# A change to a kernel

A Trainium2 kernel in Tile for eight cores. Each change is traced through the code before it is run; then its result is given, and at the end why.

## The reference

~~~python
import numpy as np
import jax
import jax.numpy as jnp
def _softmax(x, axis=-1):
    return jax.nn.softmax(x, axis=axis)
def _gelu(x):
    return jax.nn.gelu(x, approximate=True)
def _silu(x):
    return jax.nn.silu(x)
def _sigmoid(x):
    return jax.nn.sigmoid(x)
def _layernorm(x, axis=-1, eps=1e-05):
    m = jnp.mean(x, axis=axis, keepdims=True)
    v = jnp.var(x, axis=axis, keepdims=True)
    return (x - m) / jnp.sqrt(v + eps)
def _scatter_add(tgt, idx, src, axis=0):
    return tgt.at[idx].add(src)
def _segment_sum(src, seg, n):
    return jax.ops.segment_sum(src, seg, n)
kernel_name = 'mk_rec_standalone_d1_rec_r8_a2f685'
def setup_float32(seed: int=0):
    np.random.seed(seed)
    _w = jnp.asarray
    def _rec_inputs():
        import jax
        import jax.numpy as jnp
        _rk = jax.random.key(0)
        r_entity_idxs = jax.random.bernoulli(jax.random.fold_in(_rk, 1), 0.5, (1024, 12500)).astype(jnp.float32)
        return r_entity_idxs
    r_entity_idxs = _rec_inputs()
    def _L0_rec_setup():
        import jax, jax.numpy as jnp
        import numpy as np
        BATCH = 256
        N_ENTITIES = 12500
        LATENT = 128
        key = jax.random.key(0)
        k1, k2 = jax.random.split(key)
        entity_idxs = jax.random.randint(k1, (BATCH, N_ENTITIES), 0, 2).astype(jnp.float32)
        W = jax.random.normal(k2, (LATENT, N_ENTITIES), dtype=jnp.float32) * (1.0 / np.sqrt(N_ENTITIES))
        return {'entity_idxs': entity_idxs, 'W': W}
    _L0_rec_all = _L0_rec_setup()
    _L0_rec_in = {k: v for k, v in _L0_rec_all.items() if k in ('W',)}
    del _L0_rec_all
    return {'r_entity_idxs': r_entity_idxs, 'L0_rec_W': _L0_rec_in['W']}
def reference_float32(r_entity_idxs, L0_rec_W):
    import jax
    import jax.numpy as jnp
    def _L0_rec_ref(entity_idxs, W):
        import jax, jax.numpy as jnp
        import numpy as np
        BATCH = 256
        N_ENTITIES = 12500
        LATENT = 128
        entities = jnp.einsum('be,le->bl', entity_idxs, W)
        s = jnp.sum(entity_idxs, axis=1)
        s_safe = jnp.where(s != 0, s, 1.0)
        scale = jnp.where(s != 0, 1.0 / s_safe, 1.0)
        return entities * scale[:, None]
    y = _L0_rec_ref(r_entity_idxs, L0_rec_W)
    return y
_drawn_inputs = setup_float32
def setup_float32(seed=0):
    import zlib
    import numpy as np
    out = dict(_drawn_inputs(seed))
    spreads = {}
    factors = {}
    for name, (base, spread) in spreads.items():
        noise = np.random.default_rng([zlib.crc32(name.encode()), seed]).standard_normal(out[name].shape)
        drawn = base * np.exp(spread * noise) if base else spread * noise
        out[name] = jnp.asarray(drawn.astype(out[name].dtype))
    for name, factor in factors.items():
        out[name] = (out[name] * factor).astype(out[name].dtype)
    return out
def setup_inputs():
    return {k: jnp.asarray(v).astype(jnp.bfloat16) for k, v in setup_float32(0).items()}
def reference(**inputs):
    out = reference_float32(**{k: v.astype(jnp.float32) for k, v in inputs.items()})
    return jax.tree.map(lambda v: v.astype(jnp.bfloat16), out)
~~~

## The kernel

This version passes the check below.

~~~python
import concourse.bass as bass
from concourse import mybir
from concourse.libnrt import ArmIdentity
from concourse.masks import make_identity
from concourse.replica_groups import get_dma_mask_from_physical
BF = mybir.dt.bfloat16
F32 = mybir.dt.float32
U32 = mybir.dt.uint32
ALU = mybir.AluOpType
P = 128
E = 12500
CE = 1536
G = CE // 4
NB = 8
CB = G // 64
REM0 = 8 * CE
REM = E - REM0
LOADS = [(0, 8), (8, 8), (16, 8), (24, 6), (30, 2)]
R1 = 5
R2 = NB - R1
GROUPS = [list(range(8))]
PE_, ACT_, POOL_, SP_, DVE_ = (
    mybir.EngineType.PE,
    mybir.EngineType.Activation,
    mybir.EngineType.Pool,
    mybir.EngineType.SP,
    mybir.EngineType.DVE,
)
def input_shard_spec():
    return {}
def kernel(tc, ins, outs):
    nc = tc.nc
    x, w, out = ins["r_entity_idxs"], ins["L0_rec_W"], outs[0]
    phys_of = {a.logical: a.pa for a in (ArmIdentity(k, n=128) for k in range(128))}
    def mask(src, dst):
        return get_dma_mask_from_physical(phys_of[src].phys, phys_of[dst].phys)
    def arrivals(dst):
        base = dst - dst % 8
        return sum(
            mask(s, dst).bit_count() for s in range(base, base + 8) if s != dst
        )
    with (
        tc.tile_pool(name="sb", bufs=1) as sb,
        tc.tile_pool(name="ps", bufs=1, space=bass.MemoryType.PSUM) as ps,
        tc.manual_schedule(engines={PE_, ACT_, DVE_, POOL_, SP_}),
    ):
        ident = sb.tile([P, P], BF, name="ident")
        junk = sb.tile([P, 512], BF, name="junk")
        wst = sb.tile([P, 4, G], BF, name="wst")
        wtr = sb.tile([P, CB, P], U32, name="wtr")
        wt1 = sb.tile([P, CB, 2, 129], BF, name="wt1")
        xst = [sb.tile([P, n, G], BF, name=f"xst{h0}") for h0, n in LOADS]
        def pieces(k):
            for t, (h0, n) in zip(xst, LOADS):
                a, b = max(h0, 4 * k), min(h0 + n, 4 * k + 4)
                if a < b:
                    yield t, a - h0, a - 4 * k, b - a
        xtr = [sb.tile([P, CB, P], U32, name=f"xtr{k}") for k in range(NB)]
        xl = sb.tile([P, 256], BF, name="xl")
        wl = sb.tile([P, 256], BF, name="wl")
        xlt = sb.tile([P, 2, P], BF, name="xlt")
        wlt = sb.tile([P, 2, 129], BF, name="wlt")
        part = [sb.tile([P, 130], BF, name=f"part{k}") for k in range(R1)]
        recv1 = sb.tile([P, 9, 130], BF, name="recv1")
        recv2 = sb.tile([P, R2, 9, 130], BF, name="recv2")
        ygat = sb.tile([P, R1, P], BF, name="ygat")
        y1 = sb.tile([P, P], BF, name="y1")
        y2 = sb.tile([P, R2, P], BF, name="y2")
        small = sb.tile([P, R2 + 1, 4], F32, name="small")
        part += [recv2[:, k, 7, :] for k in range(R2)]
        nc.vector.memset(junk[:].bitcast(F32), 0.0)
        nc.vector.memset(recv1[:].bitcast(F32), 0.0)
        nc.vector.memset(recv2[:].bitcast(F32), 0.0)
        nc.vector.memset(ygat[:].bitcast(F32), 0.0)
        for arm in tc.SwitchCoreId([SP_], n=128):
            r = arm.logical % 8
            c0 = r * CE
            lb = (r - 1) % 8
            def load(dst, src, rows, gs=range(4)):
                for g in gs:
                    nc.sync.dma_start(
                        out=dst[32 * g : 32 * g + 32, :, :],
                        in_=src[rows, c0 + g * G : c0 + (g + 1) * G].rearrange(
                            "(h i) e -> i h e", i=32
                        ),
                    )
            for j, (h0, n) in enumerate(LOADS):
                rows = slice(32 * h0, 32 * (h0 + n))
                if j == 0:
                    load(xst[j][:], x, rows, [0, 1])
                    load(wst[:], w, slice(0, P))
                    load(xst[j][:], x, rows, [2, 3])
                else:
                    load(xst[j][:], x, rows)
                if j == 1:
                    nc.sync.dma_start(out=xl[:], in_=x[lb * P : (lb + 1) * P, E - 256 : E])
                    nc.sync.dma_start(out=wl[:], in_=w[:, E - 256 : E])
        make_identity(nc, ident[:])
        nc.gpsimd.memset(wt1[:, :, :, 128:129], 1.0)
        nc.gpsimd.memset(wlt[:, :, 128:129], 1.0)
        warm = ps.tile([P, 512], F32, name="warm")
        def idle(n):
            for _ in range(n):
                nc.tensor.matmul(
                    warm[:], lhsT=junk[:, 0:128], rhs=junk[:], start=True, stop=True
                )
        idle(12)
        def turn(dst, src, c0, c1):
            nc.vector.transpose(
                out=dst[:, c0:c1, :].rearrange("p c (h i) -> p h c i", i=32),
                in_=src.bitcast(U32)[:, :, 32 * c0 : 32 * c1],
            )
        for c in range(0, CB, 2):
            turn(wtr[:], wst[:], c, c + 2)
            nc.scalar.copy(
                out=wt1[:, c : c + 2, :, 0:128].rearrange("p c t l -> p c l t"),
                in_=wtr[:, c : c + 2, :].bitcast(BF).rearrange("p c (l t) -> p c l t", t=2),
            )
        def evac(dst, acc):
            nc.scalar.copy(out=dst[:, 0:128], in_=acc[:, 0:128])
            nc.scalar.copy(out=dst.bitcast(F32)[:, 64:65], in_=acc[:, 128:129])
        def stage(k, acc, step):
            ps_ = list(pieces(k))
            for n, (t, a, b, m) in enumerate(ps_):
                st = step if n == len(ps_) - 1 else CB
                for c0 in range(0, CB, st):
                    turn(
                        xtr[k][:, :, 32 * b : 32 * (b + m)], t[:, a : a + m, :], c0, c0 + st
                    )
            xb = xtr[k][:].bitcast(BF).rearrange("p c (b t) -> p c t b", t=2)
            for c in range(CB):
                for t in range(2):
                    nc.tensor.matmul(
                        acc[:, 0:129],
                        lhsT=xb[:, c, t, :],
                        rhs=wt1[:, c, t, :],
                        start=(c == 0 and t == 0),
                        stop=(c == CB - 1 and t == 1),
                    )
            evac(part[k][:] if k < R1 else part[k], acc)
        def left():
            tp = ps.tile([P, 4, P], BF, name="tp")
            sizes = [128, REM - 128]
            o = 256 - REM
            for q, sz in enumerate(sizes):
                nc.tensor.transpose(tp[0:sz, q, :], xl[:, o + q * P : o + q * P + sz], ident[:])
                nc.tensor.transpose(
                    tp[0:sz, 2 + q, :], wl[:, o + q * P : o + q * P + sz], ident[:]
                )
            for q, sz in enumerate(sizes):
                nc.scalar.copy(out=xlt[0:sz, q, :], in_=tp[0:sz, q, :])
                nc.scalar.copy(out=wlt[0:sz, q, 0:128], in_=tp[0:sz, 2 + q, :])
            al = ps.tile([P, 512], F32, name="accl", tag="acc", bufs=2)
            for q, sz in enumerate(sizes):
                nc.tensor.matmul(
                    al[:, 0:129],
                    lhsT=xlt[0:sz, q, :],
                    rhs=wlt[0:sz, q, :],
                    start=q == 0,
                    stop=q == 1,
                )
            evac(recv1[:, 8, :], al)
            evac(recv2[:, R2 - 1, 8, :], al)
        def fold(acc, srcs, fresh):
            for j, s in enumerate(srcs):
                nc.tensor.matmul(
                    acc[:, 0:128],
                    lhsT=ident[:],
                    rhs=s,
                    start=fresh and j == 0,
                    stop=j == len(srcs) - 1,
                    skip_group_check=not fresh,
                )
        def divisor(sm, got):
            nc.vector.reduce_sum(
                out=sm[:, 0:1],
                in_=got.bitcast(F32)[:, :, 64:65].rearrange("p r o -> p (r o)"),
                axis=mybir.AxisListType.X,
            )
            nc.vector.scalar_tensor_tensor(
                out=sm[:, 1:2],
                in0=sm[:, 0:1],
                scalar=0.0,
                in1=sm[:, 0:1],
                op0=ALU.is_equal,
                op1=ALU.add,
            )
            nc.vector.reciprocal(out=sm[:, 2:3], in_=sm[:, 1:2])
        with tc.collective(
            replica_groups=GROUPS, shared_outs=[recv1[:], recv2[:], ygat[:]], sems=R2 + 3
        ) as cc:
            s1, s3, own, *s2 = cc.sems
            sent = [0] * 8
            def push(me, to, dst, src, sem):
                pa = phys_of[to]
                m = mask(me, to)
                sent[me % 8] += m.bit_count()
                cc.remote_dma(
                    dst,
                    src,
                    remote_sem=sem,
                    local_sem=own,
                    dma_engine_mask=m,
                    pid=pa.pnc,
                    routing_id=pa.rid,
                )
            acc = [
                ps.tile([P, 512], F32, name=f"acc{k}", tag="acc", bufs=2)
                if k < R1
                else ps.tile([P, 512], F32, name=f"acc{k}")
                for k in range(NB)
            ]
            for k in range(NB - 1):
                stage(k, acc[k], CB if k else 2)
                if k == 1:
                    left()
                idle(1)
            for arm in tc.SwitchCoreId([POOL_], n=128):
                me, r = arm.logical, arm.logical % 8
                sent[r] = 0
                for k in range(R1):
                    if r == k + 1:
                        nc.gpsimd.tensor_copy(recv1[:, r, :], part[k][:])
                    else:
                        push(me, me - r + k + 1, recv1[:, r, :], part[k][:], s1)
                if 1 <= r <= R1:
                    cc.wait_inc(s1, arrivals(me), acquire=[recv1[:, 0:8, :]])
            accr = ps.tile([P, 512], F32, name="accr")
            fold(accr, [recv1[:, j, 0:128] for j in (8, *range(8))], True)
            stage(NB - 1, acc[NB - 1], 2)
            divisor(small[:, R2, :], recv1[:])
            nc.scalar.mul(y1[:], accr[:, 0:128], small[:, R2, 2:3])
            for arm in tc.SwitchCoreId([POOL_], n=128):
                me, r = arm.logical, arm.logical % 8
                base = me - r
                for k in range(R2):
                    if r:
                        push(me, base, recv2[:, k, r - 1, :], part[R1 + k], s2[k])
                        if r == R1 + 1 + k:
                            push(me, base, recv2[:, k, 8, :], recv1[:, 8, :], s2[k])
                if 1 <= r <= R1:
                    push(me, base, ygat[:, r - 1, :], y1[:], s3)
                if not r:
                    for k in range(R2):
                        extra = R1 + 1 + k
                        n = arrivals(me)
                        if extra < 8:
                            n += mask(base + extra, me).bit_count()
                        cc.wait_inc(s2[k], n, acquire=[recv2[:, k, 0:7, :]] + ([recv2[:, k, 8, :]] if extra < 8 else []))
                    cc.wait_inc(
                        s3,
                        sum(mask(base + q, me).bit_count() for q in range(1, R1 + 1)),
                        acquire=[ygat[:]],
                    )
                cc.wait_inc(own, sent[r], block_collective=True)
            for k in range(R2):
                fold(acc[R1 + k], [recv2[:, k, j, 0:128] for j in (8, *range(7))], False)
                divisor(small[:, k, :], recv2[:, k, :, :])
                nc.scalar.mul(y2[:, k, :], acc[R1 + k][:, 0:128], small[:, k, 2:3])
        nc.sync.dma_start(
            out=out[0 : R1 * P, :].rearrange("(k p) l -> p k l", p=P), in_=ygat[:]
        )
        for k in range(R2):
            eng = nc.scalar if k % 2 else nc.sync
            eng.dma_start(out=out[(R1 + k) * P : (R1 + k + 1) * P, :], in_=y2[:, k, :])
~~~

## The check

Each version is built for the chip and then run in the instruction-level simulator with its race detector on. The run must end, and the outputs must be finite and agree with the reference within bounds. A version can fail by a data race, a semaphore race, a deadlock, NaN or inf, wrong values, a read of memory that it has not written, or a refusal by the build. The simulator fills memory that was never written with NaN and refuses most reads of bytes that still belong to an earlier tile. Tile gives a tile its slot at its first write; tiles of one tag take their slots in the order in which the code first writes them, while other ready work may be reordered; a deadlock over slots is found when the kernel is built. The race detector takes semaphore waits and drains, with what follows from them, as order. Queue order serves between TensorE's matmuls and transposes, except in the row-tile case below; on another engine it does not order a compute instruction's write after an earlier compute instruction's read, whatever the distance. It also counts as data races, when nothing orders them, two engines on one PSUM bank and 32-partition quadrant, reads included; two matmuls from different row tiles of one tiling mode into one bank and quadrant; and two Pool instructions in which different Q7 cores both read or both write the same 16 partitions, the cores being counted from each operand's start partition. A wait on an engine's compute instruction covers its earlier compute instructions. Most reads of SBUF or PSUM bytes last written under another tensor's name are refused, padding included.

## Change 1, to the kernel above

~~~diff
--- before.py
+++ after.py
@@ -15,7 +15,7 @@
 CB = G // 64
 REM0 = 8 * CE
 REM = E - REM0
-LOADS = [(0, 8), (8, 8), (16, 8), (24, 6), (30, 2)]
+LOADS = [(0, 8), (8, 8), (16, 8), (24, 8)]
 R1 = 5
 R2 = NB - R1
 GROUPS = [list(range(8))]
@@ -90,8 +90,16 @@
                     load(xst[j][:], x, rows, [0, 1])
                     load(wst[:], w, slice(0, P))
                     load(xst[j][:], x, rows, [2, 3])
+                elif j < len(LOADS) - 1:
+                    load(xst[j][:], x, rows)
                 else:
-                    load(xst[j][:], x, rows)
+                    for h in range(n):
+                        nc.sync.dma_start(
+                            out=xst[j][:, h, :],
+                            in_=x[
+                                32 * (h0 + h) : 32 * (h0 + h + 1), c0 : c0 + CE
+                            ].rearrange("i (g e) -> g i e", g=4),
+                        )
                 if j == 1:
                     nc.sync.dma_start(out=xl[:], in_=x[lb * P : (lb + 1) * P, E - 256 : E])
                     nc.sync.dma_start(out=wl[:], in_=w[:, E - 256 : E])
@@ -120,13 +128,16 @@
             nc.scalar.copy(out=dst[:, 0:128], in_=acc[:, 0:128])
             nc.scalar.copy(out=dst.bitcast(F32)[:, 64:65], in_=acc[:, 128:129])
         def stage(k, acc, step):
-            ps_ = list(pieces(k))
-            for n, (t, a, b, m) in enumerate(ps_):
-                st = step if n == len(ps_) - 1 else CB
-                for c0 in range(0, CB, st):
-                    turn(
-                        xtr[k][:, :, 32 * b : 32 * (b + m)], t[:, a : a + m, :], c0, c0 + st
-                    )
+            for t, a, b, m in pieces(k):
+                for h, n in [(0, m)] if k < 6 else [(h, 1) for h in range(m)]:
+                    st = step if h == m - 1 or k < 6 else CB
+                    for c0 in range(0, CB, st):
+                        turn(
+                            xtr[k][:, :, 32 * (b + h) : 32 * (b + h + n)],
+                            t[:, a + h : a + h + n, :],
+                            c0,
+                            c0 + st,
+                        )
             xb = xtr[k][:].bitcast(BF).rearrange("p c (b t) -> p c t b", t=2)
             for c in range(CB):
                 for t in range(2):
@@ -138,18 +149,21 @@
                         stop=(c == CB - 1 and t == 1),
                     )
             evac(part[k][:] if k < R1 else part[k], acc)
-        def left():
+        sizes = [128, REM - 128]
+        def left_turn():
+            o = 256 - REM
             tp = ps.tile([P, 4, P], BF, name="tp")
-            sizes = [128, REM - 128]
-            o = 256 - REM
             for q, sz in enumerate(sizes):
-                nc.tensor.transpose(tp[0:sz, q, :], xl[:, o + q * P : o + q * P + sz], ident[:])
+                nc.tensor.transpose(
+                    tp[0:sz, q, :], xl[:, o + q * P : o + q * P + sz], ident[:]
+                )
                 nc.tensor.transpose(
                     tp[0:sz, 2 + q, :], wl[:, o + q * P : o + q * P + sz], ident[:]
                 )
             for q, sz in enumerate(sizes):
                 nc.scalar.copy(out=xlt[0:sz, q, :], in_=tp[0:sz, q, :])
                 nc.scalar.copy(out=wlt[0:sz, q, 0:128], in_=tp[0:sz, 2 + q, :])
+        def left():
             al = ps.tile([P, 512], F32, name="accl", tag="acc", bufs=2)
             for q, sz in enumerate(sizes):
                 nc.tensor.matmul(
@@ -190,11 +204,11 @@
             replica_groups=GROUPS, shared_outs=[recv1[:], recv2[:], ygat[:]], sems=R2 + 3
         ) as cc:
             s1, s3, own, *s2 = cc.sems
-            sent = [0] * 8
+            sent = [0] * 128
             def push(me, to, dst, src, sem):
                 pa = phys_of[to]
                 m = mask(me, to)
-                sent[me % 8] += m.bit_count()
+                sent[me] += m.bit_count()
                 cc.remote_dma(
                     dst,
                     src,
@@ -212,22 +226,27 @@
             ]
             for k in range(NB - 1):
                 stage(k, acc[k], CB if k else 2)
-                if k == 1:
+                if k < 2:
+                    idle(1)
+                if k == 2:
+                    left_turn()
+                if k == 3:
                     left()
-                idle(1)
             for arm in tc.SwitchCoreId([POOL_], n=128):
                 me, r = arm.logical, arm.logical % 8
-                sent[r] = 0
                 for k in range(R1):
                     if r == k + 1:
                         nc.gpsimd.tensor_copy(recv1[:, r, :], part[k][:])
                     else:
                         push(me, me - r + k + 1, recv1[:, r, :], part[k][:], s1)
+                if r > R1:
+                    k = r - R1 - 1
+                    push(me, me - r, recv2[:, k, 8, :], recv1[:, 8, :], s2[k])
                 if 1 <= r <= R1:
                     cc.wait_inc(s1, arrivals(me), acquire=[recv1[:, 0:8, :]])
             accr = ps.tile([P, 512], F32, name="accr")
             fold(accr, [recv1[:, j, 0:128] for j in (8, *range(8))], True)
-            stage(NB - 1, acc[NB - 1], 2)
+            stage(NB - 1, acc[NB - 1], 3)
             divisor(small[:, R2, :], recv1[:])
             nc.scalar.mul(y1[:], accr[:, 0:128], small[:, R2, 2:3])
             for arm in tc.SwitchCoreId([POOL_], n=128):
@@ -236,8 +255,6 @@
                 for k in range(R2):
                     if r:
                         push(me, base, recv2[:, k, r - 1, :], part[R1 + k], s2[k])
-                        if r == R1 + 1 + k:
-                            push(me, base, recv2[:, k, 8, :], recv1[:, 8, :], s2[k])
                 if 1 <= r <= R1:
                     push(me, base, ygat[:, r - 1, :], y1[:], s3)
                 if not r:
@@ -252,7 +269,6 @@
                         sum(mask(base + q, me).bit_count() for q in range(1, R1 + 1)),
                         acquire=[ygat[:]],
                     )
-                cc.wait_inc(own, sent[r], block_collective=True)
             for k in range(R2):
                 fold(acc[R1 + k], [recv2[:, k, j, 0:128] for j in (8, *range(7))], False)
                 divisor(small[:, k, :], recv2[:, k, :, :])
@@ -263,3 +279,5 @@
         for k in range(R2):
             eng = nc.scalar if k % 2 else nc.sync
             eng.dma_start(out=out[(R1 + k) * P : (R1 + k + 1) * P, :], in_=y2[:, k, :])
+        for arm in tc.SwitchCoreId([POOL_], n=128):
+            cc.wait_inc(own, sent[arm.logical], block_collective=True)
~~~

### Trace

1. The diff in order.
 - `LOADS`: the pieces (24,6) and (30,2) become (24,8); tile `xst24` grows, `xst30` goes.
 - Load loop: the last entry uses eight DMAs, one per 32-row block, each to all 128 partitions.
 - `stage`: for k of 6 and 7 the turns go block by block.
 - `left` splits into `left_turn` (bank `tp`, `xlt`, `wlt`) and `left` (tag `acc`).
 - `sent` is keyed by all 128 cores and its reset goes.
 - `idle(1)` runs only for k < 2; `left_turn` follows stage 2 and `left` follows stage 3.
 - The push of `recv1[:, 8, :]` moves to the first Pool switch.
 - The step of the last stage goes from 2 to 3.
 - The wait on `own` moves past the collective and the output DMAs.

2. Coverage of the new load. For j=3, h0=24, n=8: `out=xst[j][:, h, :]` is [128, 384]. Its source is rows 32*(24+h) to 32*(25+h) and columns c0 to c0+1536, viewed as "g i e" = [4, 32, 384]. Elements: 128*384 = 49152 on both sides. Source order puts (g, i) on partition 32g+i. The old loads put column group g on partitions 32g to 32g+31 with i inside, which is the same map. h=0 takes rows 768 to 799, h=4 takes 896 to 927, h=7 takes 992 to 1023. All eight blocks are written.

3. Is that DMA legal? The destination has two dims and the source three, while the other loads have equal shapes. The SBUF side steps partitions only in dim 0, which is what the Trainium skill's DMA page asks; the extra dim is on the DRAM side. Runs are 768 bytes, contiguous. Slowest dims 128 and 4 would give k = 4 engines, a speed matter. Descriptors are far below 65,535. Whether the builder insists on equal shapes is not shown in the printed lines; sizes and order agree. This remains a modest risk.

4. The `pieces` loop by hand. k=0: tile 0, (a,b,m) = (0,0,4). k=5: tile 2, (4,0,4). k=6: a=max(24,24)=24, b=28, giving (xst24,0,0,4). k=7: (4,0,4). Each k now yields one piece. For k=0 the list is `[(0, m)]` and st=step=2, with c0 = 0, 2, 4, as before. For k=3 st=6, one turn. For k=6, h=0..3 have st=6, four turns. For k=7, h=0..2 have st=6 and h=3 has st=3, c0 = 0, 3. CB=6 divides by 3, so no block is skipped.

5. Shapes of the single-block turn at k=7, h=3, c0=3: `dst` is columns 96 to 127 of `xtr[7]`, blocks 3 to 5, viewed [128,1,3,32]. The source is `t[:, 7:8, :]` as U32, columns 96 to 192, [128,1,96]. Both hold 96 words in multiples of 32, and 32x32 blocks are what the VectorE transpose does. The four h writes cover 32-column stripes 0 to 3, so every `lhsT` element of stages 6 and 7 has a writer.

6. PSUM. Banks: warm 1, acc 2, acc5 to acc7 3, tp 1, accr 1, eight in all, unchanged. First writes of the tag now go acc0, acc1, acc2, acc3, accl, acc4. Could the tag deadlock? accl needs the slot of acc2, whose readers are the `evac` copies issued on ScalarE before it; acc4 needs the slot of acc3, evacuated before accl. ScalarE's own order has evac of acc2, the four copies from `tp`, evac of acc3, evac of accl. Each waits on earlier matmuls and other work earlier in the code. No cycle.

7. `left_turn` and `left` names. `sizes` = [128, 84] is now in the enclosing scope and both functions see it; `o` = 44 lives in `left_turn`, the only user. `xlt` and `wlt[..., 0:128]` are written by ScalarE after stage 2 and read after stage 3; column 128 of `wlt` comes from the Pool memset. For q=1 only rows 0 to 83 are read, all written. `tp` gets all transposes before its first copy, with Tile's dependency between them.

8. The early push. r=6 gives k=0, r=7 gives k=1; the old test `r == R1 + 1 + k` selected the same pairs. The source row 8 of `recv1` is written by `evac(recv1[:, 8, :], al)` after stage 3, earlier in the code than the switch, and later only read by `fold` and `divisor`. Could it land on core 0 against a local write? Core 0 writes `recv2[:, k, 7, :]` for the parts and `recv2[:, 2, 8, :]` in `left`; rows (0,8) and (1,8) have only the memset before the collective, on whose shared outputs the first-phase pushes also rely through the ready signal. Disjoint bytes close it.

9. s2 totals. For k=0 core 0 waits on arrivals from seven peers plus the mask of core 6, unchanged; an earlier increment only fills the same total. A partial sum cannot satisfy it, since the threshold is the sum of all pushes. Row 8 remains in the `acquire` for k=0 and 1, ahead of the fold.

10. `sent`. Python traces each arm once. For core 1: first phase r=1, four remote pushes, then three to base and one of y1. `sent[1]` sums just these. For core 6: five plus one early push plus three. Without a reset, indices 0 to 127 keep the arms apart; with `% 8` and no reset they would have mixed. The last switch is traced after both pushing switches, so the values are complete.

11. The moved wait. Inside the collective no line now waits on `own`. Does anything overwrite a source of a push afterwards? `part[0..4]`, `recv2` row 7, `recv1` row 8 and `y1` are bufs=1 tiles with no later write. The outputs need ygat and y2, guarded by the s3 and s2 waits. `own` is met only by the full total at the end. The open point is calling `cc.wait_inc(..., block_collective=True)` after the `with` has closed; the lines of the collective's exit are left out.

12. Removed `idle` matmuls wrote only `warm`, which nobody reads, so no dependency went with them.

13. Weighing: data paths, counts and slots all agree. The riskiest new access is the early remote write into `recv2[:, k, 8, :]`, closed by disjoint rows and the unchanged s2 total. Left over are the 2-D against 3-D DMA shapes and the wait after the collective's close, neither shown to fail. The forecast is a pass.

Verdict before the run: it passes the check (chance of passing: 71 in 100).

### Result

The version passed the check.

## Why change 1 passed

A near version deadlocked:

~~~text
concourse.bass_interp.DeadlockException: Deadlock detected!
 Core 1 deadlocked waiting for Sem103 (collective_2_88), sem=112 is_ge 1072 in instruction I-6280
 Core 1 deadlocked waiting for Sem97 (barrier_Pool_Activation_PE_DVE_SP_release), sem=0 is_ge 1 in instruction I-6414
~~~

From that version to this one:

~~~diff
--- before.py
+++ after.py
@@ -205,9 +205,9 @@
         ) as cc:
             s1, s3, own, *s2 = cc.sems
-            sent = [0] * 8
+            sent = [0] * 128
             def push(me, to, dst, src, sem):
                 pa = phys_of[to]
                 m = mask(me, to)
-                sent[me % 8] += m.bit_count()
+                sent[me] += m.bit_count()
                 cc.remote_dma(
                     dst,
@@ -235,5 +235,4 @@
             for arm in tc.SwitchCoreId([POOL_], n=128):
                 me, r = arm.logical, arm.logical % 8
-                sent[r] = 0
                 for k in range(R1):
                     if r == k + 1:
@@ -282,3 +281,3 @@
             eng.dma_start(out=out[(R1 + k) * P : (R1 + k + 1) * P, :], in_=y2[:, k, :])
         for arm in tc.SwitchCoreId([POOL_], n=128):
-            cc.wait_inc(own, sent[arm.logical % 8], block_collective=True)
+            cc.wait_inc(own, sent[arm.logical], block_collective=True)
~~~

The place that could break most easily is the moved wait on `own`. It now stands in a third Pool `SwitchCoreId` loop, traced after all arms of both pushing switches, so its total must be kept per arm. `sent = [0] * 128`, `sent[me] += m.bit_count()` and `sent[arm.logical]` do that.

The near version had eight counters. `sent[r] = 0` ran only in the first switch, so each counter kept one first-phase total. The second switch then added its pushes for all sixteen arms with the same `r`.

For core 1 the message shows this: `sem=112 is_ge 1072`. With f for the first phase and s for the second, f + s = 112 and f + 16s = 1072. So s = 64 and f = 48: four second-phase pushes at 16 each, summed sixteen times. The announced total can never arrive. As `block_collective=True` is a Pool wait, Pool stops there, and the `Sem97` barrier wait is likely its consequence.

In the kernel before the change, the wait stood in the second switch's own arm, read before later arms added. It was right for arms 0 to 7 and too large for later ones that push in the second switch, which is all but those with r = 0 (not run). The rule comes from the code: a total read at trace time must hold one arm's pushes.

On a chip. No chip run of this version is shown, and a pass in the simulator leaves that open.

The trace in hindsight. Step 10 decided it: four, three and one pushes for core 1, five, one and three for core 6, and a wait traced after both switches. These recount correctly.

Step 10 is only short: it names mixing for `% 8` without a reset, while the near version mixed with the reset present, since the second switch has none.

The result settles, in the simulator, the three-dim DMA source of step 3 and the wait after the collective's close of step 11. Both had rested on lines left out, the builder's shape rule and the collective's exit.

To carry over. When a semaphore wait is moved out of the switch arm that counts its sends into a later switch, check that the Python counter is keyed by the full core number. A reset in only one of the earlier loops does not keep the arms apart.
